# A change to a kernel

A Trainium2 kernel in raw Bass. Each change is traced through the code before it is run; then its result is given, and at the end why.

## The inputs

From the reference program:

~~~python
kernel_name = 'mk_sandwich_d1_jaxref_r8_ff4c01'
_drawn_inputs = setup_inputs
def setup_inputs(seed: int=0):
    np.random.seed(seed)
    _w = jnp.asarray
    def _L0_attn_setup():
        import jax, jax.numpy as jnp
        import numpy as np
        B, S, EMB = (2, 256, 512)
        NHEADS, KVHEADS, HEAD_D = (32, 8, 128)
        SPLITS = (NHEADS * HEAD_D, KVHEADS * HEAD_D, KVHEADS * HEAD_D)
        key = jax.random.key(seed)
        k1, k2, k3 = jax.random.split(key, 3)
        q = jax.random.normal(k1, (B, S, EMB), dtype=jnp.float32)
        w_qkv = jax.random.normal(k2, (sum(SPLITS), EMB), dtype=jnp.float32) * 0.02
        w_dense = jax.random.normal(k3, (EMB, NHEADS * HEAD_D), dtype=jnp.float32) * 0.02
        return {'q': q, 'w_qkv': w_qkv, 'w_dense': w_dense}
    _L0_attn_in = _L0_attn_setup()
    def _L0_ffn_setup():
        import jax, jax.numpy as jnp
        import numpy as np
        BS = 128
        FP8_MAX = 448.0
        def act_quant(x):
            T, K = x.shape
            xb = x.reshape(T, K // BS, BS)
            amax = jnp.max(jnp.abs(xb), axis=-1)
            scale = amax / FP8_MAX + 1e-12
            xq = (xb / scale[:, :, None]).reshape(T, K)
            return (xq, scale)
        def linear_dsv3(x, wq, w_scale):
            T, K = x.shape
            N = wq.shape[0]
            xq, xs = act_quant(x)
            xdq = (xq.reshape(T, K // BS, BS) * xs[:, :, None]).reshape(T, K)
            wdq = (wq.reshape(N // BS, BS, K // BS, BS) * w_scale[:, None, :, None]).reshape(N, K)
            return xdq @ wdq.T
        key = jax.random.key(seed)
        ks = jax.random.split(key, 4)
        DIM, INTER = (512, 1792)
        def make_qweight(k, n, m):
            w = jax.random.normal(k, (n, m), dtype=jnp.float32) * 0.02
            wb = w.reshape(n // BS, BS, m // BS, BS)
            amax = jnp.max(jnp.abs(wb), axis=(1, 3))
            scale = amax / FP8_MAX + 1e-12
            wq = (wb / scale[:, None, :, None]).reshape(n, m)
            return (wq, scale)
        x = jax.random.normal(ks[0], (2, 128, DIM), dtype=jnp.float32)
        w1, w1_scale = make_qweight(ks[1], INTER, DIM)
        w3, w3_scale = make_qweight(ks[2], INTER, DIM)
        w2, w2_scale = make_qweight(ks[3], DIM, INTER)
        return {'x': x, 'w1': w1, 'w1_scale': w1_scale, 'w3': w3, 'w3_scale': w3_scale, 'w2': w2, 'w2_scale': w2_scale}
    _L0_ffn_in = _L0_ffn_setup()
    _d = {'L0_attn_q': _L0_attn_in['q'], 'L0_attn_w_qkv': _L0_attn_in['w_qkv'], 'L0_attn_w_dense': _L0_attn_in['w_dense'], 'L0_ffn_w1': _L0_ffn_in['w1'], 'L0_ffn_w1_scale': _L0_ffn_in['w1_scale'], 'L0_ffn_w3': _L0_ffn_in['w3'], 'L0_ffn_w3_scale': _L0_ffn_in['w3_scale'], 'L0_ffn_w2': _L0_ffn_in['w2'], 'L0_ffn_w2_scale': _L0_ffn_in['w2_scale']}
    _x0 = _d['L0_attn_q']
    _d['L0_attn_q'] = jax.random.normal(jax.random.fold_in(jax.random.key(seed), 1), (1, 1024, 512), dtype=_x0.dtype)
    del _x0
    return _d
def setup_inputs(seed=0):
    import zlib
    import numpy as np
    out = dict(_drawn_inputs(seed))
    spreads = {}
    factors = {}
    for name, (base, spread) in spreads.items():
        noise = np.random.default_rng([zlib.crc32(name.encode()), seed]).standard_normal(out[name].shape)
        drawn = base * np.exp(spread * noise) if base else spread * noise
        out[name] = jnp.asarray(drawn.astype(out[name].dtype))
    for name, factor in factors.items():
        out[name] = (out[name] * factor).astype(out[name].dtype)
    return out
~~~

## The kernel

This version passes the check below. Parts that the changes do not touch are left out, as marked.

~~~python
from contextlib import ExitStack
import concourse.bass as bass
from concourse import mybir
F32 = mybir.dt.float32
F32R = mybir.dt.float32r
ALU = mybir.AluOpType
ACT = mybir.ActivationFunctionType
AXX = mybir.AxisListType.X
P = 128
BANK = 512
KB = 1024
NEG = -1.0e38
# ... lines 13 to 15 left out
def sandwich_kernel(nc, x, w_v, w_qk, w_dense, w_up, w_down, s_up, s_down, out):
    S, D = x.shape
    G, HG = w_dense.shape[0], w_dense.shape[2]
    KT = D // P
    NT = S // P
    C = w_up.shape[0]
    CW = w_up.shape[3] // 2
    CB = CW // P
    SCALE = float(P) ** -0.5
    TPB = BANK // P
    T = G * NT
    HALVES = w_qk.shape[0]
# ... lines 28 to 34 stand in the diff
                ("P4", 1, A22, T4), ("P3", 3, S4, B22)]
    def quad_heads(q):
        if q < G // 2:
            return ("k", q), ("k", G // 2 + q)
        r, head = (q - G // 2) // HG, (q - G // 2) % HG
        return ("q", 2 * r * HG + head), ("q", (2 * r + 1) * HG + head)
    VALUES = ([(i, 0) for i in range(NT)] + [(i, 1) for i in range(NT // 2, NT)] + [(i, 1) for i in range(NT // 2)])
    def p_banks(t):
# ... lines 43 to 49 stand in the diff
        if t == 0:
            shares = [[], [], [], []]
        elif not two:
# ... lines 53 to 70 stand in the diff
            if following:
                items += [("P", t, 1, 0), *exps, ("Y", t - 1, 2), ("P", t, 1, 1), ("Y", t - 1, 3),
                          ("P", t, 1, 2), ("PV", t, 0), ("P", t, 1, 3), ("PV", t, 1)]
            else:
                items += [("P", t, 1, 0), ("Y", t - 1, 3), ("P", t, 1, 1), ("P", t, 1, 2), ("PV", t, 0), ("PV", t, 1),
                          ("P", t, 1, 3)]
        items += exps if not two else []
        if t >= 1:
            items.append(("A", t - 1))
        if last:
            if 1 <= s <= KT or s >= NT - CB:
                items.append(("W", s - 1 if s <= KT else KT + s - (NT - CB)))
            items += [(kind, s - lag) for kind, lag in (("stat_y", 1), ("root_y", 1), ("root_x1", 2), ("quantise", 4))
                      if s >= lag]
        elif s in (4, 6):
            items.append(("D", g + 1, (s - 4) // 2))
# ... lines 87 to 97 left out
    with ExitStack() as ctx:
        base = -(-nc.sbuf_base // 64) * 64
        def at(name, kb, shape, dt=F32):
            return nc.alloc_sbuf_tensor_at(name, shape, dt, offset=base + int(kb * KB))
        def sem(name):
            return ctx.enter_context(nc.semaphore(name))
        PARTS = ("hi", "lo")
        xf = [at(f"xf_{p}", 28 * n, [P, 7 * 2, BANK], F32R) for n, p in enumerate(PARTS)]
        wf = [[at(f"wf{e}_{p}", 56 + 28 * e + 14 * n, [P, 7, 2, 2 * P], F32R) for n, p in enumerate(PARTS)]
              for e in range(2)]
        tsum = at("tsum", 84, [P, 4, 2, BANK])
        ssum = at("ssum", 112, [P, 4, 2, 2 * P])
        cA, cB = at("cA", 120, [P, S]), at("cB", 124, [P, S])
        vout = at("vout", 128, [P, 3, BANK])
        p1, u2, u3 = (at(n, 128 + 2 * k, [P, BANK]) for k, n in enumerate(("p1", "u2", "u3")))
        raw = [at(f"raw{e}", 134 + 8 * e, [P, KT, BANK]) for e in range(2)]
        wv = [at(f"wv_{p}", 150 + 16 * n, [P, KT, 2 * BANK], F32R) for n, p in enumerate(PARTS)]
        xt = at("xt", 182, [P, NT, D])
        xT32 = at("xT32", 198, [P, KT, S])
        pT = [at(f"pT_{p}", 16 * n, [P, NT, BANK], F32R) for n, p in enumerate(PARTS)]
        wd = [[at(f"wd{e}_{p}", (182, 32)[e] + 8 * n, [P, HG, D], F32R) for n, p in enumerate(PARTS)] for e in range(2)]
        v = [[at(f"v{e}_{p}", (206, 48)[e] + 4 * n, [P, NT, P], F32R) for n, p in enumerate(PARTS)] for e in range(2)]
        probs = at("probs", 56, [P, HG, S])
# ... lines 121 to 134 stand in the diff
        spare = [214 * KB]
        def small(name, shape):
            count = 1
            for n in shape[1:]:
                count *= n
            here = spare[0]
            spare[0] += -(-count * 4 // 32) * 32
            assert base + spare[0] <= 224 * KB
            return nc.alloc_sbuf_tensor_at(name, shape, F32, offset=base + here)
        mask = small("mask", [P, S])
        ident = small("ident", [P, P])
        s_up_b = small("s_up_b", [P, s_up.shape[1]])
        s_down_b = small("s_down_b", [P, s_down.shape[1]])
        negmax, lsum, rsum = (small(n, [P, HG]) for n in ("negmax", "lsum", "rsum"))
        st = small("st", [P, 2, 6])
        mv, mv1 = small("mv", [P, NT, 2]), small("mv1", [P, NT, 2])
        rstd, rstd1, nmean, nmean1 = (small(n, [P, NT]) for n in ("rstd", "rstd1", "nmean", "nmean1"))
        half = small("half", [P, 1])
        amax, qs, qr = (small(n, [P, 2, KT]) for n in ("amax", "qs", "qr"))
# ... lines 154 to 160 stand in the diff
        psT = ctx.enter_context(nc.psum_tensor("psT", [P, 2, BANK], F32))
        psOY = ctx.enter_context(nc.psum_tensor("psOY", [P, 2, BANK], F32))
        psO, psY = psOY[:, 0, :], psOY[:, 1, :]
        quad_bank = [psT[:, 0, :], psT[:, 1, :], psO, psY]
        x_in = [sem(f"x_in{i}") for i in range(NT)]
        scales_in = sem("scales_in")
        wv0_in = [sem(f"wv0_in{k}") for k in range(KT)]
        wv1_in = sem("wv1_in")
# ... lines 169 to 175 stand in the diff
                                                                         "ffn_step"))
        wv_hi, wv_lo_pool, wv_lo_dve = sem("wv_hi"), sem("wv_lo_pool"), sem("wv_lo_dve")
        stat_x, rstd_x, offset_x, xn_ready = (sem(n) for n in ("stat_x", "rstd_x", "offset_x", "xn_ready"))
        x_full, x_hi, x_lo, x32_ready = (sem(n) for n in ("x_full", "x_hi", "x_lo", "x32_ready"))
        vu_full, vu_done = sem("vu_full"), sem("vu_done")
# ... lines 181 to 187 stand in the diff
        centered, yn_ready, x1n_ready, own_step, xn1_ready = (sem(n) for n in ("centered", "yn_ready", "x1n_ready",
                                                                              "own_step", "xn1_ready"))
        t_full, t_hi, t_done = sem("t_full"), sem("t_hi"), sem("t_done")
        s_full, s_done, e_done, r_done, p_ready = (sem(n) for n in ("s_full", "s_done", "e_done", "r_done", "p_ready"))
        o_full, o_hi, o_done, y_full, y_done = (sem(n) for n in ("o_full", "o_hi", "o_done", "y_full", "y_done"))
        scaled, up_ready, down_ready = sem("scaled"), sem("up_ready"), sem("down_ready")
        gu_full, g_done, h_made, h_step, h_scaled, h_ready = (sem(n) for n in ("gu_full", "g_done", "h_made", "h_step",
                                                                              "h_scaled", "h_ready"))
        ht_full, ht_hi, ht_done, d_full, d_done = (sem(n) for n in ("ht_full", "ht_hi", "ht_done", "d_full", "d_done"))
        z_ready, fin_ready, last_ready = sem("z_ready"), sem("fin_ready"), sem("last_ready")
# ... lines 198 to 200 left out
        def x_rows(t, i):
            first = 2 * B11 if i < NT // 2 else 2 * T4
            return t[:, first:first + KT, i % TPB * P:(i % TPB + 1) * P]
# ... lines 204 to 247 stand in the diff
            for table, source in ((s_up_b, s_up), (s_down_b, s_down)):
# ... lines 249 to 255 stand in the diff
                    load_half(0)
                if u == NT:
                    sp.wait_ge(wv_lo_pool, 2 + KT)
                    load_half(1)
            for q in range(QUADS):
# ... lines 261 to 263 left out
                scratch = k_scr if kind_a == "k" else q_scr
# ... lines 265 to 267 left out
                sp.wait_ge(w_done, 5 * q + 5)
                sp.dma_start(scratch[a], cA[:]).then_inc(outA, 16)
                if q == G // 2 + HG:
# ... lines 271 to 289 stand in the diff
            sp.wait_ge(s_full, (G - 1) * NT * HG)
            sp.wait_ge(o_full, (G - 1) * NT)
            for i in ORDER:
                sp.dma_start(x1[:, i, :], x[i * P:(i + 1) * P, :]).then_inc(x_in[i], 16)
            with sp.Fori(1, C) as c:
                sp.wait_ge(ffn_free, c)
                sp.dma_start(raw_up[:], w_up[c]).then_inc(ffn_in, 16)
                sp.dma_start(raw_down[:], w_down[c]).then_inc(ffn_in, 16)
            for s, i in enumerate(ORDER):
                if s < NT - 1:
# ... lines 300 to 302 left out
                sp.dma_start(out[i * P:(i + 1) * P, :], x1[:, i, :]).then_inc(out_done, 16)
            sp.wait_ge(out_done, 16 * NT)
        @block.gpsimd
        def _(pool):
            PIECES = KT + CB
# ... lines 308 to 310 left out
            def low(dst, source, hi):
                return nc.gpsimd.tensor_tensor(dst, source, hi.bitcast(F32), ALU.subtract)
            def values_weight(f, k):
                pool.wait_ge(wv_hi, f * KT + k + 1)
                cols = slice(f * BANK, (f + 1) * BANK)
                low(wv[1][:, k, cols], raw[f][:, k, :], wv[0][:, k, cols]).then_inc(wv_lo_pool, 1)
# ... lines 317 to 320 left out
            def weight_sums(n):
                fa, fb = [[raw[n % 2][:, 2 * e:2 * e + 2, f * 2 * P:(f + 1) * 2 * P] for e in range(2)]
# ... lines 323 to 328 left out
                for k, (to, a, b, op) in enumerate(sums):
                    if k >= 2:
                        pool.wait_ge(ssum_ready, 4 * n + (1, 3)[k - 2])
                    nc.gpsimd.tensor_tensor(ssum[:, to], a, b, op).then_inc(ssum_ready, 1)
            def weight_blocks(n):
                for k, (block_, f, e) in enumerate(((A11, 0, 0), (A12, 0, 1), (A22, 1, 1))):
# ... lines 335 to 344 stand in the diff
                    if g >= 2:
                        pool.wait_ge(y_full, (g - 1) * NT)
                hi, lo = (t[:, h, :] for t in wd[g % 2])
                nc.gpsimd.tensor_scalar(hi, raw_wd[:, h, :], 1.0, 1.0, ALU.mult, ALU.mult).then_inc(pool_step, 1)
                pool.wait_ge(pool_step, g * HG + h + 1)
                low(lo, raw_wd[:, h, :], hi).then_inc(wd_ready, 1)
            def norm_head(t, h):
                pool.wait_ge(r_done, softmax_count(t, h))
                cols = (ORDER[t % NT] + 1) * P
                nc.gpsimd.tensor_scalar(probs[:, h, 0:cols], probs[:, h, 0:cols], rsum[:, h:h + 1], 1.0,
# ... lines 355 to 357 left out
            def prepare(c, slot, k):
                if k < KT:
                    source, (hi, lo) = raw_up[:, k, :], [t[:, k, :] for t in up_w[slot]]
# ... lines 361 to 370 left out
                nc.gpsimd.tensor_scalar(hi, source, 1.0, 1.0, ALU.mult, ALU.mult).then_inc(ffn_step, 1)
                pool.wait_ge(ffn_step, step + 2)
                low(lo, source, hi).then_inc(done, 1)
                if k == PIECES - 1:
                    pool.wait_ge(up_ready, c * KT + KT)
                    pool.wait_ge(down_ready, c * CB + CB)
                    pool.sem_inc(ffn_free, 1)
            def quantise(tile, scale, inverse, done):
                wait_apart()
                for b in range(tile.shape[1] // P):
                    last = nc.gpsimd.tensor_scalar(tile[:, b * P:(b + 1) * P], tile[:, b * P:(b + 1) * P],
                                                   inverse[:, b:b + 1], scale[:, b:b + 1], ALU.mult, ALU.mult)
                last.then_inc(done, 1)
# ... lines 384 to 389 left out
            def feed_forward_chunk(c, slot, following):
                for i in range(NT):
                    quantise_hidden(c * NT + i, i % 2)
                    if following:
                        if i == 0:
                            pool.wait_ge(ffn_in, 32 * c + 64)
                            pool.wait_ge(gu_full, c * NT)
                        if i == KT:
# ... lines 398 to 400 left out
                    elif i >= 2:
                        finish(i - 2)
            def finish(s):
                if s < NT:
                    inverse_root(rstd, mv, s, stat_fin, rstd_fin)
                if s >= 1:
                    i = ORDER[s - 1]
                    pool.wait_ge(z_ready, s)
                    nc.gpsimd.tensor_tensor(x1[:, i, :], x1[:, i, :], y[:, i, :], ALU.add).then_inc(fin_ready, 1)
            nc.gpsimd.memset(half[:], -0.5).then_inc(const_ready, 1)
            nc.gpsimd.memset(ident[:], 0.0).then_inc(const_ready, 1)
            pool.wait_ge(const_ready, 2)
# ... lines 413 to 420 stand in the diff
                    inverse_root(rstd, mv, i + 2, stat_x, rstd_x)
                whole_x(i)
                if 2 <= i < 2 + KT:
                    values_weight(1, i - 2)
            nc.gpsimd.memset(mask[:], 0.0).then_inc(const_ready, 1)
            pool.wait_ge(const_ready, 4)
            nc.gpsimd.affine_select(out=mask[:, S - P:S], in_=mask[:, S - P:S], compare_op=ALU.is_ge, fill=NEG,
# ... lines 428 to 430 left out
            for q in range(QUADS):
                n = q // 2 + 1
                if q % 2 == 0 and n < HALVES:
                    weight_sums(n)
                    if n == 1:
                        pool.wait_ge(tf_lo, 4)
# ... lines 437 to 444 stand in the diff
            for h in range(HG):
                norm_head(0, h)
# ... lines 447 to 454 stand in the diff
                elif kind == "W":
# ... lines 456 to 462 stand in the diff
                elif kind == "root_y":
                    inverse_root(rstd, mv, *args, stat_y, rstd_y)
                elif kind == "root_x1":
                    inverse_root(rstd1, mv1, *args, stat_x1, rstd_x1)
                elif kind == "quantise":
                    quantise_tile(*args)
# ... lines 469 to 471 left out
            for n in range(NT):
                quantise_hidden(n, n % 2)
                if n < 3:
                    quantise_tile(NT - 3 + n)
                if n == 0:
# ... lines 477 to 482 stand in the diff
                for e in range(2):
                    feed_forward_chunk(2 * r + 1 + e, (1 + e) % 2, True)
# ... lines 485 to 489 left out
        def _(act):
            def normalise_x(i):
                act.wait_ge(offset_x, i + 1)
                nc.scalar.activation(xt[:, i, :], xt[:, i, :], ACT.Identity, bias=nmean[:, i:i + 1],
                                     scale=rstd[:, i:i + 1]).then_inc(xn_ready, 1)
            def values_weight(f, k):
                if f == 0:
                    act.wait_ge(wv0_in[k], 16)
                elif k == 0:
                    act.wait_ge(wv1_in, 16)
                nc.scalar.copy(wv[0][:, k, f * BANK:(f + 1) * BANK], raw[f][:, k, :]).then_inc(wv_hi, 1)
            def hi_of_x(i):
                act.wait_ge(x_full, i + 1)
                bank = psS[:, i % 4 // 2, i % 2 * BANK:(i % 2 + 1) * BANK]
                nc.scalar.copy(x_rows(xf[0], i), bank.rearrange("p (k c) -> p k c", c=P)).then_inc(x_hi, 1)
            def take_values(u):
                act.wait_ge(vu_full, u + 1)
                if u >= 3:
                    act.wait_ge(v_out[u % 3], 16 * (u // 3))
                nc.scalar.copy(vout[:, u % 3, :], quad_bank[u % 4]).then_inc(vu_done, 1)
            def hi_of_sum(k):
# ... lines 511 to 513 left out
                nc.scalar.copy(xf[0][:, 2 * (T1 + k):2 * (T1 + k) + 2, :], tsum[:, k]).then_inc(tf_hi, 1)
            def weight_blocks(n):
                act.wait_ge(raw_in[n % 2], 16 * (n // 2 + 1))
                for block_, f, e in ((A11, 0, 0), (A12, 0, 1), (A22, 1, 1)):
                    nc.scalar.copy(wf[n % 2][0][:, block_],
                                   raw[n % 2][:, 2 * e:2 * e + 2, f * 2 * P:(f + 1) * 2 * P]).then_inc(wa_hi, 1)
            def weight_sums(n):
# ... lines 521 to 531 stand in the diff
                src = psT[:, TURN[item] % 2, 0:dst.shape[1] * P].rearrange("p (a b) -> p a b", b=P)
                nc.scalar.copy(dst, src).then_inc(t_hi, 1)
            def exponentials(t, h):
                act.wait_ge(s_done, softmax_count(t, h))
                row = probs[:, h, 0:(ORDER[t % NT] + 1) * P]
# ... lines 537 to 545 left out
            def norms(kind, s):
                tile = y[:, ORDER[s], :]
                if kind == "center_y":
                    center(tile, tile, nmean, s, stat_y)
                elif kind == "norm_y":
                    norm(tile, rstd, s, rstd_y, max(2 * s, 1), yn_ready)
                elif kind == "center_x1":
                    center(tile, x1[:, ORDER[s], :], nmean1, s, stat_x1)
                elif kind == "norm_x1":
                    norm(tile, rstd1, s, rstd_x1, min(2 * s + 3, 2 * NT), x1n_ready)
            def hi_of_xn1(i):
                act.wait_ge(t_full, T_ATT + i + 1)
                nc.scalar.copy(tile_of(xn1T[0], ORDER[i]),
                               psT[:, i % 2, :].rearrange("p (a b) -> p a b", b=P)).then_inc(t_hi, 1)
            def silu_gate(n, slot):
                act.wait_ge(gu_full, n + 1)
                nc.scalar.activation(g_sb[:, slot, :], psS[:, slot, 0:CW], ACT.Silu).then_inc(g_done, 1)
# ... lines 563 to 575 stand in the diff
                    normalise_x(u + 2)
                    hi_of_x(u + 2)
                if 1 <= u < 1 + KT:
                    values_weight(1, u - 1)
# ... lines 580 to 588 left out
            for q in range(QUADS):
                act.wait_ge(p_full, 7 * q + 1)
                if q == 0:
                    for e in range(3):
                        act.wait_ge(v_out[e], 16 * len(range(e, UNITS, 3)))
                else:
                    act.wait_ge(w_done, 5 * q - 4)
                nc.scalar.copy(p1[:], quad_bank[0]).then_inc(a_done, 1)
# ... lines 597 to 602 left out
                nc.scalar.copy(cA[:, 0:BANK], quad_bank[0]).then_inc(a_done, 1)
                n = q // 2 + 1
                if q % 2 == 0 and n < HALVES:
                    if n == 1:
                        act.wait_ge(tf_lo, 4)
                    else:
# ... lines 609 to 616 stand in the diff
                kind, *args = item
                if kind == "P":
# ... lines 619 to 626 stand in the diff
                elif kind in ("center_y", "norm_y", "center_x1", "norm_x1"):
                    norms(kind, *args)
# ... lines 629 to 649 left out
        def _(dve):
# ... lines 651 to 665 left out
            def x_statistics(i):
                dve.wait_ge(x_in[i], 16)
# ... lines 668 to 670 left out
            def x_offset(i):
                dve.wait_ge(rstd_x, i + 1)
                nc.vector.tensor_scalar(nmean[:, i:i + 1], mv[:, i, 0:1], rstd[:, i:i + 1], -1.0, ALU.mult,
                                        ALU.mult).then_inc(offset_x, 1)
# ... lines 675 to 678 left out
            def values_weight(k):
                dve.wait_ge(wv_hi, k + 1)
                lo_part(wv[1][:, k, 0:BANK], raw[0][:, k, :], wv[0][:, k, 0:BANK]).then_inc(wv_lo_dve, 1)
# ... lines 682 to 697 left out
            def masked_max(t, h):
                dve.wait_ge(s_full, softmax_count(t, h))
                i = ORDER[t % NT]
                cols, col = (i + 1) * P, score_offset(i)
# ... lines 702 to 708 left out
            def lo_of_turn(item):
                hi, lo = turned(item)
                dve.wait_ge(t_hi, TURN[item] + 1)
                src = psT[:, TURN[item] % 2, 0:lo.shape[1] * P].rearrange("p (a b) -> p a b", b=P)
                lo_part(lo, src, hi).then_inc(t_done, 1)
# ... lines 714 to 720 left out
            def output_statistics(s):
                dve.wait_ge(y_done, (G - 1) * NT + s + 1)
                statistics(y[:, ORDER[s], :], s, mv, stat_y, nmean)
            def residual(s):
                i = ORDER[s]
                dve.wait_ge(x_in[i], 32)
# ... lines 727 to 744 left out
            def lo_of_xn1(i):
                hi, lo = (tile_of(t, ORDER[i]) for t in xn1T)
                dve.wait_ge(t_hi, T_ATT + i + 1)
                lo_part(lo, psT[:, i % 2, :].rearrange("p (a b) -> p a b", b=P), hi).then_inc(t_done, 1)
# ... lines 749 to 758 left out
            def lo_of_hidden(n, slot):
                dve.wait_ge(ht_hi, n + 1)
                lo_part(hT[1][:, slot, :], psS[:, slot, BANK:BANK + CW], hT[0][:, slot, :]).then_inc(ht_done, 1)
            def add_down(n, s, first):
                dve.wait_ge(d_full, n + 1)
                tile, bank = y[:, ORDER[s], :], psOY[:, s % 2, :]
                if first:
                    nc.vector.tensor_copy(tile, bank).then_inc(d_done, 1)
# ... lines 767 to 777 stand in the diff
                lo_of_x(i - 1)
                x_offset(i)
# ... lines 780 to 786 left out
            for q in range(QUADS):
# ... lines 788 to 818 left out
                nc.vector.tensor_tensor(cB[:, BANK:S], quad_bank[3], u3[:], ALU.add).then_inc(w_done, 1)
                dve.wait_ge(p_full, 7 * q + 6)
                nc.vector.tensor_tensor(cB[:, 0:BANK], u3[:], quad_bank[1], ALU.subtract).then_inc(w_done, 1)
# ... lines 822 to 824 left out
                nc.vector.tensor_tensor(cA[:, BANK:S], quad_bank[3], u2[:], ALU.add).then_inc(w_done, 1)
            inverse_sum(0, 2)
            inverse_sum(0, 3)
            for item in ATTENTION:
# ... lines 829 to 837 left out
                elif kind == "O":
                    dve.wait_ge(o_hi, args[0] + 1)
# ... lines 840 to 898 left out
        def _(pe):
            def product(dst, pieces, start=True, stop=True, resumed=False):
                terms = [t for lhs, rhs in pieces for t in split_passes(lhs, rhs)]
                for k, (a, b) in enumerate(terms):
                    last = nc.tensor.matmul(dst, a, b, start=(start and k == 0), stop=(stop and k == len(terms) - 1),
                                            skip_group_check=resumed)
                return last
            def turn_tile(bank, src):
# ... lines 907 to 912 stand in the diff
                    pe.wait_ge(x_lo, i - 3)
                turn_tile(psS[:, i % 4 // 2, i % 2 * BANK:(i % 2 + 1) * BANK], xt[:, i, :]).then_inc(x_full, 1)
            def values(u):
# ... lines 916 to 919 left out
                if u == NT:
                    pe.wait_ge(wv_lo_pool, 2 + KT)
# ... lines 922 to 927 stand in the diff
                last.then_inc(vu_full, 1)
            def quad(q, between):
                n, j = divmod(q, 2)
# ... lines 931 to 933 left out
                for k, (name, bank, a, b) in enumerate(PRODUCTS):
# ... lines 935 to 939 left out
                    elif name == "P6" and q >= 1:
                        pe.wait_ge(w_done, 5 * q - 1)
                    elif name == "P2":
                        pe.wait_ge(a_done, 2 * q + 1)
                    elif name == "P7" and q >= 1:
                        pe.wait_ge(w_done, 5 * q - 3)
                    elif name == "P5" and q >= 1:
                        pe.wait_ge(w_done, 5 * q)
                    elif name == "P4":
                        pe.wait_ge(w_done, 5 * q + 1)
                    elif name == "P3":
# ... lines 951 to 954 left out
                    if k == 1:
                        for h in between:
# ... lines 957 to 971 stand in the diff
                _, t, b, h = item
                turn = TURN[item]
                if turn >= 2:
                    pe.wait_ge(t_done, turn - 1)
                elif turn == 0:
# ... lines 977 to 982 left out
                for j in range(b * TPB, min((b + 1) * TPB, ORDER[t % NT] + 1)):
                    last = nc.tensor.transpose(bank[:, (j % TPB) * P:(j % TPB + 1) * P],
                                               probs[:, h, j * P:(j + 1) * P], ident[:])
                last.then_inc(t_full, 1)
            def weighted_values(t, j):
                i = ORDER[t % NT]
                if j == 0:
                    if t == 0:
                        pe.wait_ge(w_done, 5 * QUADS - 3)
# ... lines 992 to 998 stand in the diff
                    last = nc.tensor.matmul(psO, a, b, start=(j == 0 and k == 0), stop=(j == i and k == 2))
                if j == i:
                    last.then_inc(o_full, 1)
            def output_share(t, h):
                if h == 0:
# ... lines 1004 to 1008 left out
                    if t % NT == 0:
                        pe.wait_ge(wd_ready, (t // NT + 1) * HG)
                terms = split_passes([u[:, h * P:(h + 1) * P] for u in oT], [u[:, h, :] for u in wd[t // NT % 2]])
                for k, (a, b) in enumerate(terms):
                    last = nc.tensor.matmul(psY, a, b, start=(h == 0 and k == 0), stop=(h == HG - 1 and k == 2))
                if h == HG - 1:
                    last.then_inc(y_full, 1)
            def turn_xn1(i):
# ... lines 1017 to 1019 left out
                turn_tile(psT[:, i % 2, :], y[:, ORDER[i], :]).then_inc(t_full, 1)
            def gate_up(n, slot, i, up):
                if not isinstance(n, int) or n >= 2:
                    pe.wait_ge(h_made, n - 1)
                product(psS[:, slot, 0:BANK], [([t[:, m, i * P:(i + 1) * P] for t in xn1T], [t[:, m, :] for t in up])
                                               for m in range(KT)]).then_inc(gu_full, 1)
            def turn_hidden(n, slot):
# ... lines 1027 to 1029 left out
                for m in range(CB):
                    last = nc.tensor.transpose(psS[:, slot, BANK + m * P:BANK + (m + 1) * P],
                                               h_sb[:, slot, m * P:(m + 1) * P], ident[:])
                last.then_inc(ht_full, 1)
            def down(n, slot, weights):
                pe.wait_ge(ht_done, n + 1)
                if not isinstance(n, int) or n >= 2:
                    pe.wait_ge(d_done, n - 1)
                product(psOY[:, slot, :], [([t[:, slot, m * P:(m + 1) * P] for t in hT],
# ... lines 1039 to 1046 stand in the diff
                    turn_x(u + 2)
            for q in range(QUADS):
                if q == QUADS - 1:
# ... lines 1050 to 1052 left out
            for item in ATTENTION:
                kind, *args = item
                if kind == "S":
                    scores(*args)
                elif kind == "P":
                    turn_probs(item)
                elif kind == "PV":
                    weighted_values(*args)
                elif kind == "Y":
                    output_share(*args)
            for n in range(NT + 1):
                if n >= 1:
                    if n == 1:
                        pe.wait_ge(up_ready, KT)
                        pe.wait_ge(s_done, T * HG)
# ... lines 1068 to 1075 left out
                if n >= 3:
                    if n == 3:
                        pe.wait_ge(down_ready, CB)
                        pe.wait_ge(y_done, T)
# ... lines 1080 to 1082 left out
            with pe.Fori(0, (C - 1) // 2) as r:
                for m in range(2 * NT):
                    n = (2 * NT) * r + NT + m
                    parity = (m // NT + 1) % 2
                    if m % NT == 0:
                        pe.wait_ge(up_ready, (2 * KT) * r + (2 + m // NT) * KT)
# ... lines 1089 to 1096 left out
def kernel(L0_attn_q, L0_attn_w_qkv, L0_attn_w_dense, L0_ffn_w1, L0_ffn_w1_scale, L0_ffn_w3, L0_ffn_w3_scale,
# ... lines 1098 to 1102 left out
    S, D = x.shape
    KT, G, HG, C = D // P, 8, 4, 7
# ... lines 1105 to 1109 left out
    w_v = columns(qkv[nq + nkv:]).reshape(P, KT, 2, G * P // 2).transpose(2, 0, 1, 3)
# ... lines 1111 to 1118 left out
    F = w1.shape[0]
    CW = F // C
    CB = CW // P
    w_up = np.concatenate([a.reshape(C, CW, KT, P).transpose(0, 3, 2, 1) for a in (w1, w3)], axis=3)
    w_down = w2.reshape(D, C, CB, P).transpose(1, 3, 2, 0)
# ... lines 1124 to 1127 left out
    arrays, args = {}, []
    for name, a in (("x", x), ("w_v", w_v), ("w_qk", w_qk), ("w_dense", w_dense), ("w_up", w_up), ("w_down", w_down),
                    ("s_up", s_up), ("s_down", s_down)):
        arrays[f"in_{name}"] = np.ascontiguousarray(a)
        args.append(nc.dram_tensor(f"in_{name}", a.shape, F32, kind="ExternalInput").ap())
    args.append(nc.dram_tensor("result", (S, D), F32, kind="ExternalOutput").ap())
# ... lines 1134 to 1136 left out
~~~

## The check

Each version is built for the chip and then run in the instruction-level simulator with its race detector on. The run must end, and the outputs must be finite and agree with the reference within bounds. A version can fail by a data race, a semaphore race, a deadlock, NaN or inf, wrong values, a read of memory that it has not written, or a refusal by the build. The simulator fills memory that was never written with NaN and refuses most reads of bytes that still belong to an earlier tile.

## Change 1, to the kernel above

~~~diff
--- before.py
+++ after.py
@@ -28,7 +28,7 @@
     QUADS = 2 * HALVES
     UNITS = 2 * NT
     assert D == BANK and HG == TPB and KT == 4 and G == 8 and NT == 8 and C % 2 == 1 and 2 * CW == BANK
-    ORDER = [t for a in range(NT // 2) for t in (a, NT - 1 - a)]
+    ORDER = [t for a in range(NT // 2) for t in (NT // 2 - 1 - a, NT - 1 - a)]
     A11, A12, A22, S1, S2, S3, S4 = range(7)
     B11, B21, T1, T2, T3, T4, B22 = range(7)
     PRODUCTS = [("P1", 0, A11, B11), ("P6", 1, S2, T2), ("P2", 0, A12, B21), ("P7", 2, S3, T3), ("P5", 3, S1, T1),
@@ -43,7 +43,7 @@
         return (ORDER[t % NT] + TPB) // TPB
     NORMS = [[("center_y", 2), ("scales", 4)], [("norm_y", 2)], [("center_x1", 3), ("residual", 2)],
              [("norm_x1", 3), ("stat_x1", 2)]]
-    PIECES_R = 12
+    PIECES_KV = 4
     def step_items(t):
         s, g, items, following, two = t % NT, t // NT, [], t < T - 1, p_banks(t) == 2
         last = g == G - 1
@@ -53,18 +53,19 @@
             shares = [[], [0], [1], [2, 3]]
         else:
             shares = [[], [0], [1], []] if following else [[], [0, 1], [], [2]]
-        exps = [("E", t, HG - 1)] if s == 1 else []
-        exps += [("E", t + 1, h) for h in range(HG - 1 if s == 0 else HG) if following]
+        exps = [("E", t + 1, h) for h in range(HG) if following]
         for h in range(HG):
             items.append(("P", t, 0, h))
             if following:
                 items.append(("S", t + 1, h))
-            if s == 1 or h >= 1:
+            if h >= 1:
                 items += exps[:1]
                 del exps[:1]
             items += [("Y", t - 1, head) for head in shares[h]]
-            if not last and s in (1, 3, 5):
-                items.append(("R", g + 1, (s - 1) // 2 * 4 + h))
+            if h == 2 and t + 2 < T:
+                items.append(("RQ", t + 2))
+            if not last and s in (4, 5) and h % 2:
+                items.append(("RKV", g + 1, (s - 4) * 2 + h // 2))
             if last:
                 items += [(kind, s - lag) for kind, lag in NORMS[h] if s >= lag]
         if two:
@@ -121,14 +122,13 @@
         oT = [at(f"oT_{p}", 72 + 2 * n, [P, BANK], F32R) for n, p in enumerate(PARTS)]
         kT = [[at(f"kT{e}_{p}", (198, 76)[e] + 4 * n, [P, S], F32R) for n, p in enumerate(PARTS)] for e in range(2)]
         y = at("y", 84, [P, NT, D])
-        qT = [[at(f"qT{e}_{p}", (150, 100)[e] + 16 * n, [P, HG, S], F32R) for n, p in enumerate(PARTS)]
-              for e in range(2)]
+        qT = [[at(f"qT{e}_{p}", 150 + 4 * e + 2 * n, [P, HG, P], F32R) for n, p in enumerate(PARTS)] for e in range(3)]
         raw_wd = at("raw_wd", 134, [P, HG, D])
-        xn1T = [at(f"xn1T_{p}", 16 * n, [P, KT, S], F32R) for n, p in enumerate(PARTS)]
+        xn1T = [at(f"xn1T_{p}", 100 + 16 * n, [P, KT, S], F32R) for n, p in enumerate(PARTS)]
         raw_up = at("raw_up", 134, [P, KT, 2 * CW])
         raw_down = at("raw_down", 142, [P, CB, D])
         hT = [at(f"hT_{p}", 146 + 2 * n, [P, 2, CW], F32R) for n, p in enumerate(PARTS)]
-        up_w = [[at(f"up{e}_{p}", 150 + 16 * e + 8 * n, [P, KT, 2 * CW], F32R) for n, p in enumerate(PARTS)]
+        up_w = [[at(f"up{e}_{p}", (162, 0)[e] + 8 * n, [P, KT, 2 * CW], F32R) for n, p in enumerate(PARTS)]
                 for e in range(2)]
         down_w = [at(f"down_{p}", 182 + 8 * n, [P, 2 * CB, D], F32R) for n, p in enumerate(PARTS)]
         x1 = at("x1", 198, [P, NT, D])
@@ -154,7 +154,7 @@
         hmax, hs, hr = (small(n, [P, 2, CB]) for n in ("hmax", "hs", "hr"))
         g_sb = mask[:, 0:2 * CW].rearrange("p (s c) -> p s c", s=2)
         h_sb = mask[:, 2 * CW:4 * CW].rearrange("p (s c) -> p s c", s=2)
-        v_scr = nc.dram_tensor("v_scr", [NT, P, G * P], F32, kind="Internal").ap()
+        v_scr = nc.dram_tensor("v_scr", [G, P, NT, P], F32, kind="Internal").ap()
         k_scr = nc.dram_tensor("k_scr", [G, P, S], F32, kind="Internal").ap()
         q_scr = nc.dram_tensor("q_scr", [G * HG, P, S], F32, kind="Internal").ap()
         psS = ctx.enter_context(nc.psum_tensor("psS", [P, 2, S], F32))
@@ -169,7 +169,8 @@
         raw_in = [sem(f"raw_in{e}") for e in range(2)]
         v_out = [sem(f"v_out{e}") for e in range(3)]
         outA, outB = sem("outA"), sem("outB")
-        qkv_in = [sem(f"qkv_in{e}") for e in range(2)]
+        kv_in = [sem(f"kv_in{e}") for e in range(2)]
+        q_in = [sem(f"q_in{e}") for e in range(3)]
         wd_in, ffn_in, out_done, ffn_free = sem("wd_in"), sem("ffn_in"), sem("out_done"), sem("ffn_free")
         const_ready = sem("const_ready")
         pool_passed, dve_passed, pool_step, ffn_step = (sem(n) for n in ("pool_passed", "dve_passed", "pool_step",
@@ -181,7 +182,7 @@
         tsum_ready, tf_hi, tf_lo = sem("tsum_ready"), sem("tf_hi"), sem("tf_lo")
         ssum_ready, wa_hi, wa_lo, ws_hi, ws_lo = (sem(n) for n in ("ssum_ready", "wa_hi", "wa_lo", "ws_hi", "ws_lo"))
         p_full, w_done, a_done = sem("p_full"), sem("w_done"), sem("a_done")
-        r_hi, r_lo = sem("r_hi"), sem("r_lo")
+        q_hi, q_lo, kv_hi, kv_lo = (sem(n) for n in ("q_hi", "q_lo", "kv_hi", "kv_lo"))
         wd_ready = sem("wd_ready")
         stat_y, stat_x1, stat_fin = (sem(f"stat_{n}") for n in ("y", "x1", "fin"))
         rstd_fin, rstd_y, rstd_x1 = sem("rstd_fin"), sem("rstd_y"), sem("rstd_x1")
@@ -204,44 +205,35 @@
         def restored(e, piece):
             if piece < 2:
                 return [t[:, piece * BANK:(piece + 1) * BANK] for t in kT[e]]
-            if piece < 10:
-                h, n = divmod(piece - 2, 2)
-                return [t[:, h, n * BANK:(n + 1) * BANK] for t in qT[e]]
-            return [t[:, (piece - 10) * TPB:(piece - 9) * TPB, :] for t in v[e]]
+            return [t[:, (piece - 2) * TPB:(piece - 1) * TPB, :] for t in v[e]]
         def turned(item):
             _, t, b, h = item
             return [u[:, b * TPB:min((b + 1) * TPB, ORDER[t % NT] + 1), h * P:(h + 1) * P] for u in pT]
         def split_passes(a, b):
             (a_hi, a_lo), (b_hi, b_lo) = a, b
             return [(a_hi, b_hi), (a_hi, b_lo), (a_lo, b_hi)]
-        def group0_pieces(q):
-            return range(2 * (q - 11), 2 * (q - 10)) if 11 <= q < 17 else range(0)
-        def restored_count(g, piece):
-            return g * PIECES_R + piece + 1
+        FIRST_KV = {11: (0, 1), 12: (2, 3)}
+        FIRST_Q = {13: 0, 14: 1}
         @block.sync
         def _(sp):
             def load_x(i):
                 sp.dma_start(xt[:, i, :], x[i * P:(i + 1) * P, :]).then_inc(x_in[i], 16)
-            def load_group(g):
+            def load_kv(g):
                 e = g % 2
-                sp.dma_start(kT[e][1][:].bitcast(F32), k_scr[g]).then_inc(qkv_in[e], 16)
-                for h in range(HG):
-                    sp.dma_start(qT[e][1][:, h, :].bitcast(F32), q_scr[g * HG + h]).then_inc(qkv_in[e], 16)
-                sp.dma_start(v[e][1][:].bitcast(F32),
-                             v_scr[:, :, g * P:(g + 1) * P].transpose([1, 0, 2])).then_inc(qkv_in[e], 16)
+                sp.dma_start(kT[e][1][:].bitcast(F32), k_scr[g]).then_inc(kv_in[e], 16)
+                sp.dma_start(v[e][1][:].bitcast(F32), v_scr[g]).then_inc(kv_in[e], 16)
+            def load_q(t):
+                g, i = t // NT, ORDER[t % NT]
+                sp.dma_start(qT[t % 3][1][:].bitcast(F32),
+                             q_scr[g * HG:(g + 1) * HG, :, i * P:(i + 1) * P].transpose([1, 0, 2])).then_inc(q_in[t % 3], 16)
             def load_dense(g):
                 sp.dma_start(raw_wd[:], w_dense[g]).then_inc(wd_in, 16)
             def load_half(n):
                 if n >= 2:
                     sp.wait_ge(wa_lo, 3 * (n - 1))
                 sp.dma_start(raw[n % 2][:], w_qk[n]).then_inc(raw_in[n % 2], 16)
-            load_x(0)
-            for k in range(KT):
-                sp.dma_start(raw[0][:, k, :], w_v[0, :, k, :]).then_inc(wv0_in[k], 16)
-                if k % 2 == 0:
-                    load_x(1 + k // 2)
-            load_x(3)
-            load_x(4)
+            for i in range(5):
+                load_x(i)
             sp.dma_start(raw[1][:], w_v[1]).then_inc(wv1_in, 16)
             for i in range(5, NT):
                 load_x(i)
@@ -249,7 +241,8 @@
                 sp.dma_start(table[:], source.broadcast_to([P, source.shape[1]])).then_inc(scales_in, 16)
             for u, (i, f) in enumerate(VALUES):
                 sp.wait_ge(vu_done, u + 1)
-                sp.dma_start(v_scr[i, :, f * BANK:(f + 1) * BANK], vout[:, u % 3, :]).then_inc(v_out[u % 3], 16)
+                sp.dma_start(v_scr[f * TPB:(f + 1) * TPB, :, i, :].transpose([1, 0, 2]),
+                             vout[:, u % 3, :].rearrange("p (g c) -> p g c", c=P)).then_inc(v_out[u % 3], 16)
                 if u == 1:
                     sp.wait_ge(wv_lo_pool, 2)
                     sp.wait_ge(wv_lo_dve, 2)
@@ -271,19 +264,24 @@
                     for e in range(3):
                         sp.wait_ge(v_out[e], 16 * len(range(e, UNITS, 3)))
                     sp.wait_ge(outA, 16 * (G // 2 + HG))
-                    load_group(0)
+                    load_kv(0)
+                    for t in range(3):
+                        load_q(t)
                 if q == QUADS - 4:
                     sp.wait_ge(wa_lo, 3 * (HALVES - 1))
                     load_dense(0)
             sp.wait_ge(outA, 16 * QUADS)
             sp.wait_ge(outB, 16 * QUADS)
-            for g in range(1, G):
-                if g >= 2:
-                    sp.wait_ge(s_full, (g - 1) * NT * HG)
-                    sp.wait_ge(o_full, (g - 1) * NT)
-                load_group(g)
-                sp.wait_ge(wd_ready, g * HG)
-                load_dense(g)
+            for t in range(3, T):
+                g, n = divmod(t, NT)
+                sp.wait_ge(s_full, (t - 2) * HG)
+                load_q(t)
+                if n == 4 and g + 1 < G:
+                    if g >= 1:
+                        sp.wait_ge(o_full, g * NT)
+                    load_kv(g + 1)
+                    sp.wait_ge(wd_ready, (g + 1) * HG)
+                    load_dense(g + 1)
             sp.wait_ge(wd_ready, G * HG)
             sp.dma_start(raw_up[:], w_up[0]).then_inc(ffn_in, 16)
             sp.dma_start(raw_down[:], w_down[0]).then_inc(ffn_in, 16)
@@ -335,10 +333,14 @@
                     pool.wait_ge(wa_hi, 3 * n + k + 1)
                     low(wf[n % 2][1][:, block_], raw[n % 2][:, 2 * e:2 * e + 2, f * 2 * P:(f + 1) * 2 * P],
                         wf[n % 2][0][:, block_]).then_inc(wa_lo, 1)
-            def restore(g, piece):
-                pool.wait_ge(r_hi, restored_count(g, piece))
+            def restore_kv(g, piece):
+                pool.wait_ge(kv_hi, g * PIECES_KV + piece + 1)
                 hi, lo = restored(g % 2, piece)
-                low(lo, lo.bitcast(F32), hi).then_inc(r_lo, 1)
+                low(lo, lo.bitcast(F32), hi).then_inc(kv_lo, 1)
+            def restore_q(t):
+                pool.wait_ge(q_hi, t + 1)
+                hi, lo = (u[:] for u in qT[t % 3])
+                low(lo, lo.bitcast(F32), hi).then_inc(q_lo, 1)
             def split_dense(g, h):
                 if h == 0:
                     pool.wait_ge(wd_in, 16 * g + 16)
@@ -413,8 +415,8 @@
             nc.gpsimd.affine_select(out=ident[:], in_=ident[:], compare_op=ALU.not_equal, fill=1.0, base=0,
                                     pattern=[[-1, P]], channel_multiplier=1).then_inc(const_ready, 1)
             inverse_root(rstd, mv, 0, stat_x, rstd_x)
+            values_weight(0, 0)
             inverse_root(rstd, mv, 1, stat_x, rstd_x)
-            values_weight(0, 0)
             values_weight(0, 2)
             for i in range(NT):
                 if i + 2 < NT:
@@ -437,8 +439,10 @@
                     else:
                         pool.wait_ge(p_full, 7 * 2 * (n - 1))
                     weight_blocks(n)
-                for piece in group0_pieces(q):
-                    restore(0, piece)
+                for piece in FIRST_KV.get(q, ()):
+                    restore_kv(0, piece)
+                if q in FIRST_Q:
+                    restore_q(FIRST_Q[q])
                 if q >= QUADS - 4 + 1 and q < QUADS - 1:
                     for h in (0, 1) if q == QUADS - 3 else (2, 3):
                         split_dense(0, h)
@@ -447,8 +451,10 @@
             for kind, *args in ATTENTION:
                 if kind == "E":
                     norm_head(*args)
-                elif kind == "R":
-                    restore(*args)
+                elif kind == "RKV":
+                    restore_kv(*args)
+                elif kind == "RQ":
+                    restore_q(*args)
                 elif kind == "D":
                     for h in (0, 1):
                         split_dense(args[0], 2 * args[1] + h)
@@ -456,7 +462,6 @@
                     if args == [0]:
                         pool.wait_ge(scales_in, 32)
                         pool.wait_ge(ffn_in, 32)
-                        pool.wait_ge(s_full, (G - 1) * NT * HG)
                     if args == [KT]:
                         pool.wait_ge(y_full, (G - 1) * NT)
                     prepare(0, 0, *args)
@@ -477,6 +482,7 @@
                     inverse_root(rstd1, mv1, NT - 1, stat_x1, rstd_x1)
                 if n == 1:
                     pool.wait_ge(ffn_in, 64)
+                    pool.wait_ge(o_full, T)
                 if 1 <= n <= PIECES:
                     prepare(1, 1, n - 1)
             with pool.Fori(0, (C - 3) // 2) as r:
@@ -521,11 +527,15 @@
                 for k in range(4):
                     act.wait_ge(ssum_ready, 4 * n + (1, 3, 2, 4)[k])
                     nc.scalar.copy(wf[n % 2][0][:, S1 + k], ssum[:, k]).then_inc(ws_hi, 1)
-            def restore(g, piece):
+            def restore_kv(g, piece):
                 if piece == 0:
-                    act.wait_ge(qkv_in[g % 2], 16 * (HG + 2) * (g // 2 + 1))
+                    act.wait_ge(kv_in[g % 2], 32 * (g // 2 + 1))
                 hi, lo = restored(g % 2, piece)
-                nc.scalar.copy(hi, lo.bitcast(F32)).then_inc(r_hi, 1)
+                nc.scalar.copy(hi, lo.bitcast(F32)).then_inc(kv_hi, 1)
+            def restore_q(t):
+                act.wait_ge(q_in[t % 3], 16 * (t // 3 + 1))
+                hi, lo = (u[:] for u in qT[t % 3])
+                nc.scalar.copy(hi, lo.bitcast(F32)).then_inc(q_hi, 1)
             def hi_of_turn(item):
                 dst = turned(item)[0]
                 act.wait_ge(t_full, TURN[item] + 1)
@@ -563,13 +573,15 @@
             def hi_of_hidden(n, slot):
                 act.wait_ge(ht_full, n + 1)
                 nc.scalar.copy(hT[0][:, slot, :], psS[:, slot, BANK:BANK + CW]).then_inc(ht_hi, 1)
-            normalise_x(0)
+            for k in range(KT):
+                act.dma_start(raw[0][:, k, :], w_v[0, :, k, :]).then_inc(wv0_in[k], 16)
             values_weight(0, 0)
             values_weight(0, 1)
+            normalise_x(0)
+            values_weight(0, 2)
             hi_of_x(0)
+            values_weight(0, 3)
             normalise_x(1)
-            values_weight(0, 2)
-            values_weight(0, 3)
             hi_of_x(1)
             for u in range(UNITS):
                 if u + 2 < NT:
@@ -609,8 +621,10 @@
                         act.wait_ge(p_full, 7 * 2 * (n - 1))
                     weight_blocks(n)
                     weight_sums(n)
-                for piece in group0_pieces(q):
-                    restore(0, piece)
+                for piece in FIRST_KV.get(q, ()):
+                    restore_kv(0, piece)
+                if q in FIRST_Q:
+                    restore_q(FIRST_Q[q])
             exponentials(0, 2)
             exponentials(0, 3)
             for item in ATTENTION:
@@ -619,8 +633,10 @@
                     hi_of_turn(item)
                 elif kind == "E":
                     exponentials(*args)
-                elif kind == "R":
-                    restore(*args)
+                elif kind == "RKV":
+                    restore_kv(*args)
+                elif kind == "RQ":
+                    restore_q(*args)
                 elif kind == "O":
                     act.wait_ge(o_full, args[0] + 1)
                     nc.scalar.copy(oT[0][:], psO).then_inc(o_hi, 1)
@@ -767,11 +783,11 @@
                 else:
                     nc.vector.tensor_tensor(tile, bank, tile, ALU.add).then_inc(d_done, 1)
             x_statistics(0)
+            x_offset(0)
             x_statistics(1)
-            x_offset(0)
+            values_weight(1)
             x_offset(1)
             lo_of_x(0)
-            values_weight(1)
             values_weight(3)
             for i in range(2, NT):
                 x_statistics(i)
@@ -907,6 +923,9 @@
                 for m in range(KT):
                     last = nc.tensor.transpose(bank[:, m * P:(m + 1) * P], src[:, m * P:(m + 1) * P], ident[:])
                 return last
+            def warm(count):
+                for _ in range(count):
+                    nc.tensor.transpose(psS[:, 1, BANK:BANK + P], ident[:], ident[:])
             def turn_x(i):
                 pe.wait_ge(xn_ready, i + 1)
                 if i >= 4:
@@ -922,6 +941,8 @@
                 for k in range(KT):
                     if u == 0:
                         pe.wait_ge((wv_lo_pool, wv_lo_dve)[k % 2], 1 + k // 2)
+                    if u == 0 and k == 2:
+                        turn_x(1)
                     last = product(quad_bank[u % 4], [([x_rows(t, i)[:, k, :] for t in xf],
                                                        [t[:, k, f * BANK:(f + 1) * BANK] for t in wv])],
                                    start=(k == 0), stop=(k == KT - 1))
@@ -957,15 +978,17 @@
                             scores(0, h)
             def scores(t, h):
                 i, e = ORDER[t % NT], t // NT % 2
-                if t % NT == 0:
-                    pe.wait_ge(r_lo, (t // NT) * PIECES_R + 2 + 2 * HG)
+                if h == 0:
+                    pe.wait_ge(q_lo, t + 1)
+                    if t % NT == 0:
+                        pe.wait_ge(kv_lo, (t // NT) * PIECES_KV + 2)
                 if softmax_count(t, h) > 2:
                     pe.wait_ge(s_done, softmax_count(t, h) - 2)
                 col, key = score_offset(i), 0
                 while key < (i + 1) * P:
                     cols = max(2 * P, min(BANK - (col + key) % BANK, (i + 1) * P - key))
                     last = product(psS[:, h % 2, col + key:col + key + cols],
-                                   [([u[:, h, i * P:(i + 1) * P] for u in qT[e]], [u[:, key:key + cols] for u in kT[e]])])
+                                   [([u[:, h, :] for u in qT[t % 3]], [u[:, key:key + cols] for u in kT[e]])])
                     key += cols
                 last.then_inc(s_full, 1)
             def turn_probs(item):
@@ -992,7 +1015,7 @@
                     else:
                         pe.wait_ge(o_done, t)
                     if t % NT == 0:
-                        pe.wait_ge(r_lo, (t // NT + 1) * PIECES_R)
+                        pe.wait_ge(kv_lo, (t // NT + 1) * PIECES_KV)
                 if j % TPB == 0:
                     pe.wait_ge(t_done, TURN["P", t, j // TPB, HG - 1] + 1)
                 for k, (a, b) in enumerate(split_passes([u[:, j, :] for u in v[t // NT % 2]], [u[:, j, :] for u in pT])):
@@ -1039,8 +1062,9 @@
                                             [t[:, weights * CB + m, :] for t in down_w])
                                            for m in range(CB)]).then_inc(d_full, 1)
             pe.wait_ge(const_ready, 3)
+            warm(24)
             turn_x(0)
-            turn_x(1)
+            warm(8)
             for u in range(UNITS):
                 values(u)
                 if u + 2 < NT:
~~~

### Trace

1. Hunks in order.
 - ORDER becomes 3,7,2,6,1,5,0,4.
 - PIECES_KV=4. `step_items` has new E, RQ and RKV items.
 - qT becomes three 4 KiB slots at 150–162 KiB. xn1T moves to 100–132, and up_w to 162 and 0.
 - v_scr is relaid as [G,P,NT,P].
 - kv_in, q_in, q_hi/lo and kv_hi/lo replace qkv_in and r_hi/lo.
 - SP gets load_kv and load_q, a per-t load loop, and five x loads first. The v_scr store is transposed.
 - Pool gets restore_kv, restore_q and a values_weight move. Its W handler loses an `s_full` wait, and an `o_full` wait is added before up_w[1].
 - ACT issues the wv0 DMAs and reorders its start. DVE reorders its start.
 - PE gets warm(), turn_x(1) inside values(0), and new waits in scores and weighted_values.

2. ORDER. p_banks stays 1,2,1,2,... A two-bank t (i=7,6,5,4) is followed by i=2,1,0,3, so the next row covers at most (3+1)*128 = 512 columns. Does E(t+1,0), placed before P(t,1,0), overwrite unread probs? P(t,1,0) reads columns from 512 up, so the two are disjoint. From a one-bank t, E(t+1,h) follows P(t,0,h), whose `act.wait_ge(t_full, TURN[item] + 1)` ACT has already passed. score_offset is left out.

3. Exps count. At h=1,2,3 items E0,E1,E2 go in. E3 comes through `*exps` in the two-bank branch or through `items += exps if not two`. All four heads appear once.

4. Space. qT is [P,4,128] fp32, 2 KiB each, so 150–162 KiB. up_w[0] is 162–178, over wv, whose readers ended before qT was loaded. up_w[1] is 0–16, over pT hi, and `pool.wait_ge(o_full, T)` covers the last PV reads. xn1T at 100–132 covers wf1, ssum, cA, cB and vout. The cA/cB stores are settled by SP's `outA` and `outB` waits, which precede load_q(3), and ACT waits on that load through q_in. No overlap is left open in the printed lines.

5. Scratch and slot reuse. v_scr[g] is [P,8,128], which matches v[e]. The store's view [P,4,128] matches the rearranged vout. load_q(t) waits `s_full >= (t-2)*HG`, so scores of t-3, the previous user of slot t%3, are finished. q_in[t%3] reaches 16*(t//3+1) with one DMA in flight per semaphore. load_kv(g+1) at n=4 waits o_full g*8 and s_full (8g+2)*4, so group g-1 is clear of slot (g+1)%2. For g=0, s_full >= 8 includes S(1), which PE issues after all quads, so xf and wf0 are free.

6. Start. Could turn_x(1) inside values(0) block? It waits xn_ready 2, from ACT normalise_x(1), which needs offset_x 2. DVE gives that after x_statistics(1) and values_weight(1), the latter needing wv_hi 2, which ACT makes first. Pool runs values_weight(0,0) and then inverse_root(1). Nothing in this chain waits for values(0).

7. First and middle groups, for progress. FIRST_Q restores t=0,1, and RQ(2) sits in step 0. In step t, RQ(t+2) needs load_q(t+2), which needs s_full >= t*4, that is S(t-1), issued in step t-2. This is available. At t=12 (g=1, n=4) SP needs s_full 40, o_full 8 and wd_ready 8. The group-1 dense split ran at steps 4 and 6, so this closes. RKV(2,0) at step 12 can then follow load_kv(2).

8. Last group: t=56..63. `if 1 <= s <= KT` appends ("W", 0) at s=1, the end of step 57. Pool's handler runs `pool.wait_ge(ffn_in, 32)`. Who raises ffn_in? Only SP, first with `sp.dma_start(raw_up[:], w_up[0]).then_inc(ffn_in, 16)` and its raw_down twin; these stand after the whole loop `for t in range(3, T)`. The removed loop ran over groups, and its last score wait, for g=7, was 6*32 = 192, met long before step 57.

9. What must SP pass before that? load_q(63) comes after `sp.wait_ge(s_full, (t - 2) * HG)` = 61*4 = 244. The 244th increment is S(60,3). S(t+1) is issued in step t, so S(60) lies in step 59.

10. Can PE reach S(60) while Pool stands at W 0? `pe.wait_ge(q_lo, t + 1)` for t=60 needs q_lo 61. q_lo is raised only by Pool's restore_q. RQ(60) is an item of step 58 (h=2, t+2=60). Pool is in order and stopped at the end of step 57, with RQ(59) as its last, so q_lo is 60.

11. Is there some slack? PE can run step 58's S(59,h), since q_lo is 60, bringing s_full to 60*4 = 240. load_q(62) needs exactly 240 and passes. load_q(63) needs 244 and does not. P(59,...) also needs norm_head(59,h), E items of step 58 on the same stopped Pool. The cycle is: Pool W 0 waits ffn_in; SP waits s_full 244; PE S(60) waits q_lo 61; Pool is at W 0. No increment from elsewhere breaks it. ATTENTION's assembly is left out, but its items come from step_items, whose s and t order this.

12. After the stop. x1 loads, W pieces and the feed-forward are not reached. Their layouts closed in step 4.

13. Weighing. No printed race or bad read is met earlier, and the numbers 240 against 244 hold on every schedule. The forecast is that the run stops in step 58–59 of attention, with Pool, SP and PE waiting on one another.

Verdict before the run: it deadlocks (chance of passing: 4 in 100).

### Result

The version deadlocked.

~~~text
DeadlockException: Deadlock detected!
simulate(): machine quiescent with 40 timeline(s) still parked — deadlock:
  core 0 I-13946: parked on SemWait { wait: SyncWait { sync_type: semaphore, id: 177, ant_name: Some("t_done"), wait_mode: sem_ge_imm, wait_value: Some(352), wait_reg: None }, receive_overhead_ns: 29 }
  core 0 I-1485: parked on SemWait { wait: SyncWait { sync_type: semaphore, id: 127, ant_name: Some("ffn_in"), wait_mode: sem_ge_imm, wait_value: Some(32), wait_reg: None }, receive_overhead_ns: 35 }
  core 0 I-4014: parked on SemWait { wait: SyncWait { sync_type: semaphore, id: 168, ant_name: Some("rstd_y"), wait_mode: sem_ge_imm, wait_value: Some(1), wait_reg: None }, receive_overhead_ns: 8 }
[cut]
~~~

## Trying a fix

Steps 8 to 11 found this: `ffn_in` at 32 is Pool's W 0 wait. The `x1` loads share the slip: DVE's `residual(0)`, step 58, waits for them behind `load_q(63)`. Both loads must precede that wait; after `load_q(60)`, group 6's o_full 56 is reachable.

~~~diff
--- before.py
+++ after.py
@@ -283,11 +283,12 @@
                     sp.wait_ge(wd_ready, (g + 1) * HG)
                     load_dense(g + 1)
-            sp.wait_ge(wd_ready, G * HG)
-            sp.dma_start(raw_up[:], w_up[0]).then_inc(ffn_in, 16)
-            sp.dma_start(raw_down[:], w_down[0]).then_inc(ffn_in, 16)
-            sp.wait_ge(s_full, (G - 1) * NT * HG)
-            sp.wait_ge(o_full, (G - 1) * NT)
-            for i in ORDER:
-                sp.dma_start(x1[:, i, :], x[i * P:(i + 1) * P, :]).then_inc(x_in[i], 16)
+                elif n == 4:
+                    sp.wait_ge(wd_ready, G * HG)
+                    sp.dma_start(raw_up[:], w_up[0]).then_inc(ffn_in, 16)
+                    sp.dma_start(raw_down[:], w_down[0]).then_inc(ffn_in, 16)
+                    sp.wait_ge(s_full, (G - 1) * NT * HG)
+                    sp.wait_ge(o_full, (G - 1) * NT)
+                    for i in ORDER:
+                        sp.dma_start(x1[:, i, :], x[i * P:(i + 1) * P, :]).then_inc(x_in[i], 16)
             with sp.Fori(1, C) as c:
                 sp.wait_ge(ffn_free, c)
~~~

At t=60 SP needs s_full 232, from S(57,3) in step 56, then wd_ready 32 from step 54 and o_full 56 from step 55. None depends on W 0 or `residual(0)`, and `load_q(60)` is already issued. The loads keep their old guards, so `raw_wd`, `kT[0]` and `v[0]` are free. What remains is a fault in the feed-forward part, such as the moved `xn1T` or `up_w`, which the stop hid; their printed ranges are disjoint. Chance of passing: 83 in 100.

The patched version passed the check.

The pass confirms that the stop is gone and that no fault after it fails the check; the patched version was not run on a chip. It cures the fault and keeps the per-step query loads. `load_q(61)` to `load_q(63)` now stand behind the `wd_ready` and `o_full` waits. That `residual(0)` waits in step 58 rests on DVE's left-out dispatch, and that `o_full` reaches 56 in step 55 rests on the left-out end of `step_items`; moving the `x1` loads was not tested alone.

## Why change 1 failed

In-order streams must not wait in a circle, and the code shows one here. Before the change, SP's loop ran per group and its last score wait was 6*32 = 192, so the loads after it came in time. The per-step loop put them behind a wait of the last group. A chip would hang too: the Trainium skill's hang guide lists unsatisfiable semaphore waits as a cause.

The trace in hindsight. The forecast was right. Step 8 decided it by finding who raises `ffn_in`; step 9's 244 and step 11's 240 recount correctly.

Step 11 is false in one link: "PE S(60) waits q_lo 61". `("root_y", 0)` follows `("W", 0)` on Pool, so ACT parks at `norm_y` in step 58 after head 1. Heads 2 and 3 of row 58 are not copied. Turns number 48 a group, so `P(58,0,3)` is turn 351, and PE likely stops at `weighted_values(58, 0)`, which waits `t_done` 352. Step 10's `q_lo` of 60 is right, but PE does not get as far as needing 61.

Step 12 passed over the `x1` loads as merely not reached. They form a likely second circle through `residual`, which the patched version also removes. The deadlocked run stops before the feed-forward, so it does not test step 4's feed-forward layouts; the patched version keeps them and passes.

To carry over. When a DMA queue's load loop is refined from per group to per step, list the loads that follow the loop and compare the loop's new last wait with the first step whose consumer needs them on an in-order engine.
